# A change to a kernel

A Trainium2 kernel in Tile for eight cores. Each change is traced through the code before it is run; then its result is given, and at the end why.

## The inputs

From the reference program:

~~~python
kernel_name = 'mk_prb_d1_jaxref_r4_77c99b'
~~~

The reference program's inputs, by name, type and shape, before any split over the cores:

~~~text
L0_attn_x: bfloat16 [8, 512, 256]
L0_attn_Wqkv: bfloat16 [256, 768]
L0_attn_bqkv: bfloat16 [768]
L0_attn_Wout: bfloat16 [256, 256]
L0_attn_bout: bfloat16 [256]
L0_ffn_router_w: bfloat16 [256, 8]
L0_ffn_router_b: bfloat16 [8]
L0_ffn_w1: bfloat16 [8, 256, 1024]
L0_ffn_b1: bfloat16 [8, 1024]
L0_ffn_w2: bfloat16 [8, 1024, 256]
L0_ffn_b2: bfloat16 [8, 256]
~~~

## The kernel

This version passes the check below.

~~~python
import numpy as np
import concourse.bass as bass
import concourse.tile as tile
from concourse import mybir
from concourse.libnrt import (
    PhysicalAddress,
    get_dma_mask_from_physical,
    logical_to_physical_core_id,
)
from concourse.kernels.custom_comms.operand import DstId, remote_transfer
F32 = mybir.dt.float32
BF = mybir.dt.bfloat16
U32 = mybir.dt.uint32
AF = mybir.ActivationFunctionType
OP = mybir.AluOpType
AX = mybir.AxisListType
NE = 8
def input_shard_spec():
    return {"L0_attn_x": (("core_a", "core_b", "hbm"), None, None)}
def kernel(tc, ins, outs):
    nc = tc.nc
    x = ins["L0_attn_x"]
    wqkv, bqkv = ins["L0_attn_Wqkv"], ins["L0_attn_bqkv"]
    wout, bout = ins["L0_attn_Wout"], ins["L0_attn_bout"]
    rw, rb = ins["L0_ffn_router_w"], ins["L0_ffn_router_b"]
    w1, b1, w2, b2 = ins["L0_ffn_w1"], ins["L0_ffn_b1"], ins["L0_ffn_w2"], ins["L0_ffn_b2"]
    out = outs[0]
    p = np.arange(128)
    c64 = np.arange(64)
    maskLR = np.stack([c64[None, :] >= (p % 64)[:, None], c64[None, :] <= (p % 64)[:, None]], 1)
    hm = np.stack([(p % 32) // 16 == 0, (p % 32) // 16 == 1], 1)
    ones32 = (np.arange(32)[None, :] // 16) == (p // 64)[:, None]
    ident = np.eye(128)
    cf = np.concatenate(
        [maskLR.reshape(128, 128), hm, ones32, ident, np.tile(np.arange(8), (128, 1))], 1
    ).astype(np.float32)
    NCF = cf.shape[1]
    cf_d = nc.inline_tensor(cf)
    with tc.sbuf_pool(name="sb", bufs=1) as sb, tc.psum_pool(name="ps", bufs=1) as psp, tc.sbuf_pool(
        name="wk", bufs=2
    ) as wk, tc.sbuf_pool(name="wt", bufs=3) as wt:
        xt = sb.tile([128, 4, 256], BF, name="xt")
        nc.sync.dma_start(out=xt[:], in_=x[0].rearrange("(t p) d -> p t d", p=128))
        cft = sb.tile([128, NCF], F32, name="cft")
        nc.scalar.dma_start(out=cft[:], in_=cf_d[:])
        wq_s = sb.tile([128, 2, 768], BF, name="wq_s")
        nc.scalar.dma_start(out=wq_s[:], in_=wqkv[:, :].rearrange("(k p) n -> p k n", p=128))
        rw_s = sb.tile([128, 2, 8], BF, name="rw_s")
        nc.sync.dma_start(out=rw_s[:], in_=rw[:, :].rearrange("(k p) n -> p k n", p=128))
        bqk_s = sb.tile([128, 4], BF, name="bqk_s")
        nc.sync.dma_start(out=bqk_s[:], in_=bqkv[0:512].rearrange("(k p) -> p k", p=128))
        bvb_s = sb.tile([128, 256], BF, name="bvb_s")
        nc.sync.dma_start(out=bvb_s[:], in_=bqkv[512:768].unsqueeze(0).broadcast_to([128, 256]))
        rbb_s = sb.tile([128, 8], BF, name="rbb_s")
        nc.sync.dma_start(out=rbb_s[:], in_=rb[:].unsqueeze(0).broadcast_to([128, 8]))
        wo_s = sb.tile([128, 2, 256], BF, name="wo_s")
        nc.sync.dma_start(out=wo_s[:], in_=wout[:, :].rearrange("(k p) n -> p k n", p=128))
        b29 = sb.tile([9, 256], BF, name="b29")
        nc.sync.dma_start(out=b29[0:8, :], in_=b2[:, :])
        nc.sync.dma_start(out=b29[8:9, :], in_=bout[:].unsqueeze(0))
        b1r = sb.tile([64, 128], BF, name="b1r")
        nc.sync.dma_start(out=b1r[:], in_=b1[:, :].rearrange("e (c p) -> (e c) p", p=128))
        identb = sb.tile([128, 128], BF, name="identb")
        mlr = sb.tile([128, 2, 64], BF, name="mlr")
        on32 = sb.tile([128, 32], BF, name="on32")
        nc.vector.tensor_copy(mlr[:].rearrange("p a b -> p (a b)"), cft[:, 0:128])
        hmf = cft[:, 128:130]
        nc.vector.tensor_copy(on32[:], cft[:, 130:162])
        nc.vector.tensor_copy(identb[:], cft[:, 162:290])
        iota8 = cft[:, 290:298]
        bqkf = sb.tile([128, 4], F32, name="bqkf")
        nc.vector.tensor_copy(bqkf[:], bqk_s[:])
        kbm = sb.tile([128, 2, 2], F32, name="kbm")
        for m in range(2):
            nc.vector.tensor_scalar(kbm[:, m, :], hmf, bqkf[:, 2 + m : 3 + m], None, OP.mult)
        xn = sb.tile([128, 4, 256], BF, name="xn")
        st = sb.tile([128, 4, 6], F32, name="st")
        mv = sb.tile([128, 4, 2], F32, name="mv")
        rstd = sb.tile([128, 4], F32, name="rstd")
        epst = sb.tile([128, 1], F32, name="epst")
        nc.vector.memset(epst[:], 1e-5)
        for t in range(4):
            nc.vector.bn_stats(st[:, t, :], xt[:, t, :])
            nc.vector.bn_aggr(mv[:, t, :], st[:, t, :])
        nc.scalar.activation(rstd[:], mv[:, :, 1], AF.Ln, bias=epst[:])
        nc.scalar.activation(rstd[:], rstd[:], AF.Exp, scale=-0.5)
        for t in range(4):
            nc.vector.tensor_scalar(xn[:, t, :], xt[:, t, :], mv[:, t, 0:1], rstd[:, t : t + 1], OP.subtract, OP.mult)
        xnT = sb.tile([128, 2, 512], BF, name="xnT")
        for k in range(2):
            pt = psp.tile([128, 512], BF, name="pt", tag="a", bufs=2)
            for t in range(4):
                nc.tensor.transpose(pt[:, t * 128 : (t + 1) * 128], xn[:, t, k * 128 : (k + 1) * 128], identb[:])
            nc.vector.tensor_copy(xnT[:, k, :], pt[:])
        pl = psp.tile([128, 4, 8], F32, name="pl", tag="a", bufs=2)
        for t in range(4):
            for k in range(2):
                nc.tensor.matmul(pl[:, t, :], xnT[:, k, t * 128 : (t + 1) * 128], rw_s[:, k, :], start=(k == 0), stop=(k == 1))
        lg = sb.tile([128, 4, 8], F32, name="lg")
        nc.vector.tensor_tensor(lg[:], pl[:], rbb_s[:].unsqueeze(1).broadcast_to([128, 4, 8]), OP.add)
        mx = sb.tile([128, 4, 8], F32, name="mx")
        mi = sb.tile([128, 4, 8], U32, name="mi")
        for t in range(4):
            nc.vector.max(mx[:, t, :], lg[:, t, :])
            nc.vector.max_index(mi[:, t, :], mx[:, t, :], lg[:, t, :])
        mif = sb.tile([128, 4, 2], F32, name="mif")
        nc.vector.tensor_copy(mif[:], mi[:, :, 0:2])
        gd = sb.tile([128, 4], F32, name="gd")
        nc.vector.tensor_tensor(gd[:], mx[:, :, 1], mx[:, :, 0], OP.subtract)
        gt = sb.tile([128, 4], F32, name="gt")
        nc.scalar.activation(gt[:], gd[:], AF.Exp)
        g1 = sb.tile([128, 4, 2], F32, name="g1")
        gs = sb.tile([128, 4], F32, name="gs")
        nc.vector.tensor_scalar(gs[:], gt[:], 1.0, None, OP.add)
        nc.vector.reciprocal(g1[:, :, 0], gs[:])
        nc.vector.tensor_tensor(g1[:, :, 1], gt[:], g1[:, :, 0], OP.mult)
        oh = sb.tile([128, 4, 2, 8], F32, name="oh")
        for k in range(2):
            nc.vector.tensor_tensor(
                oh[:, :, k, :],
                iota8.unsqueeze(1).broadcast_to([128, 4, 8]),
                mif[:, :, k].unsqueeze(2).broadcast_to([128, 4, 8]),
                OP.is_equal,
            )
        G = sb.tile([128, 4, 9], F32, name="G")
        tmpg = sb.tile([128, 4, 8], F32, name="tmpg")
        nc.vector.tensor_tensor(tmpg[:], oh[:, :, 0, :], g1[:, :, 0].unsqueeze(2).broadcast_to([128, 4, 8]), OP.mult)
        nc.vector.tensor_tensor(G[:, :, 0:8], oh[:, :, 1, :], g1[:, :, 1].unsqueeze(2).broadcast_to([128, 4, 8]), OP.mult)
        nc.vector.tensor_tensor(G[:, :, 0:8], G[:, :, 0:8], tmpg[:], OP.add)
        nc.vector.memset(G[:, :, 8:9], 1.0)
        Gb = sb.tile([128, 4, 9], BF, name="Gb")
        nc.vector.tensor_copy(Gb[:], G[:])
        pg = psp.tile([9, 512], BF, name="pg", tag="a", bufs=2)
        for t in range(4):
            nc.tensor.transpose(pg[:, t * 128 : (t + 1) * 128], Gb[:, t, :], identb[:])
        GT = sb.tile([9, 512], BF, name="GT")
        nc.vector.tensor_copy(GT[:], pg[:])
        pb1 = psp.tile([128, 64], BF, name="pb1", tag="a", bufs=2)
        nc.tensor.transpose(pb1[:], b1r[:], identb[0:64, 0:64])
        b1T = sb.tile([128, 64], F32, name="b1T")
        nc.vector.tensor_copy(b1T[:], pb1[:])
        qT = sb.tile([128, 2, 512], BF, name="qT")
        Kbd = sb.tile([128, 2, 8, 2, 64], BF, name="Kbd")
        for m in range(2):
            pq = psp.tile([128, 512], F32, name="pq", tag="a", bufs=2)
            for k in range(2):
                nc.tensor.matmul(pq[:], wq_s[:, k, m * 128 : (m + 1) * 128], xnT[:, k, :], start=(k == 0), stop=(k == 1))
            nc.scalar.activation(qT[:, m, :], pq[:], AF.Identity, bias=bqkf[:, m : m + 1])
            pk = psp.tile([128, 512], F32, name="pk", tag="a", bufs=2)
            for k in range(2):
                nc.tensor.matmul(pk[:], wq_s[:, k, 256 + m * 128 : 256 + (m + 1) * 128], xnT[:, k, :], start=(k == 0), stop=(k == 1))
            for e in range(2):
                nc.vector.tensor_scalar(
                    Kbd[:, m, :, e, :],
                    pk[:].rearrange("p (b c) -> p b c", b=8),
                    hmf[:, e : e + 1],
                    kbm[:, m, e : e + 1],
                    OP.mult,
                    OP.add,
                )
        Vbd = sb.tile([128, 8, 8, 32], BF, name="Vbd")
        nc.gpsimd.memset(Vbd[:], 0.0)
        xnTd = sb.tile([128, 2, 8, 2, 64], BF, name="xnTd")
        for e in range(2):
            nc.gpsimd.tensor_copy(xnTd[:, :, :, e, :], xnT[:].rearrange("p k (b c) -> p k b c", c=64))
        for bb in range(4):
            pv = psp.tile([128, 2, 256], F32, name="pv", tag="a", bufs=2)
            for j in range(2):
                for k in range(2):
                    nc.tensor.matmul(pv[:, j, :], xnTd[:, k, 2 * bb + j, :, :], wq_s[:, k, 512:768], start=(k == 0), stop=(k == 1))
            for e in range(2):
                for j in range(2):
                    ps_ = slice(64 * e, 64 * e + 64)
                    nc.vector.tensor_tensor(
                        Vbd[ps_, 2 * bb + j, :, 16 * e : 16 * e + 16],
                        pv[ps_, j, :].rearrange("p (r e d) -> p r e d", e=2, d=16)[:, :, e, :],
                        bvb_s[ps_, :].rearrange("p (r e d) -> p r e d", e=2, d=16)[:, :, e, :],
                        OP.add,
                    )
        P = sb.tile([128, 2, 8, 4, 192], BF, name="P")
        nc.gpsimd.memset(P[:, :, 0, :, 0:64], 0.0)
        nc.gpsimd.memset(P[:, :, 7, :, 128:192], 0.0)
        aT = sb.tile([128, 2, 512], BF, name="aT")
        def win(kb):
            lo = 64 if kb == 0 else 0
            hi = 128 if kb == 7 else 192
            return lo, hi
        for m in range(2):
            num = psp.tile([128, 512], F32, name="num", tag="num")
            den = psp.tile([128, 512], F32, name="den", tag="den")
            for kc in range(4):
                for rr in range(2):
                    s_ = psp.tile([128, 2, 512], F32, name="s_", tag="s", bufs=2)
                    for r2 in range(2):
                        r = 2 * rr + r2
                        for j in range(2):
                            kb = 2 * kc + j
                            lo, hi = win(kb)
                            q0 = 64 * kb - 64 + lo
                            nc.tensor.matmul(
                                s_[:, r2, j * 192 + lo : j * 192 + hi],
                                Kbd[32 * r : 32 * r + 32, m, kb, :, :],
                                qT[32 * r : 32 * r + 32, m, q0 : q0 + hi - lo],
                                start=True,
                                stop=True,
                            )
                    if kc in (1, 2):
                        nc.scalar.activation(
                            P[:, m, 2 * kc : 2 * kc + 2, 2 * rr : 2 * rr + 2, :].rearrange("p b r c -> p r b c"),
                            s_[:, :, 0:384].rearrange("p r (b c) -> p r b c", b=2),
                            AF.Exp,
                            scale=0.25,
                        )
                    else:
                        for j in range(2):
                            kb = 2 * kc + j
                            lo, hi = win(kb)
                            nc.scalar.activation(
                                P[:, m, kb, 2 * rr : 2 * rr + 2, lo:hi],
                                s_[:, :, j * 192 + lo : j * 192 + hi],
                                AF.Exp,
                                scale=0.25,
                            )
                pm = P[:, m, 2 * kc : 2 * kc + 2, :, :].rearrange("p b r (s c) -> p (b r) s c", c=64)[:, :, 0:3:2, :]
                nc.vector.tensor_tensor(pm, pm, mlr[:].unsqueeze(1).broadcast_to([128, 8, 2, 64]), OP.mult)
                for j in range(2):
                    kb = 2 * kc + j
                    lo, hi = win(kb)
                    q0 = 64 * kb - 64 + lo
                    for dst, wsrc in ((num, None), (den, on32)):
                        for r in range(4):
                            nc.tensor.matmul(
                                dst[32 * r : 32 * r + 32, q0 : q0 + hi - lo],
                                Vbd[:, kb, 4 * m + r, :] if wsrc is None else on32[:],
                                P[:, m, kb, r, lo:hi],
                                start=(kb == 0),
                                stop=(kb == 7),
                                skip_group_check=True,
                                tile_position=(0, 32 * r),
                            )
            rec = wk.tile([128, 512], F32, name="rec")
            nc.vector.reciprocal(rec[:], den[:])
            nc.vector.tensor_tensor(aT[:, m, :], num[:], rec[:], OP.mult)
        acc = sb.tile([128, 4, 256], F32, name="acc")
        for t in range(4):
            po = psp.tile([128, 256], F32, name="po", tag="a", bufs=2)
            ts_ = slice(t * 128, (t + 1) * 128)
            for m in range(2):
                nc.tensor.matmul(po[:], aT[:, m, ts_], wo_s[:, m, :], start=(m == 0), stop=False)
            nc.tensor.matmul(po[:], GT[:, ts_], b29[:], start=False, stop=True)
            nc.vector.tensor_tensor(acc[:, t, :], po[:], xt[:, t, :], OP.add)
        for e in range(NE):
            w1t = wt.tile([128, 2, 1024], BF, name="w1t")
            nc.sync.dma_start(out=w1t[:], in_=w1[e].rearrange("(k p) h -> p k h", p=128))
            w2t = wt.tile([128, 8, 256], BF, name="w2t")
            nc.scalar.dma_start(out=w2t[:], in_=w2[e].rearrange("(c p) d -> p c d", p=128))
            hT = wk.tile([128, 8, 512], BF, name="hT")
            for c in range(8):
                ph = psp.tile([128, 512], F32, name="ph", tag="s", bufs=2)
                for k in range(2):
                    nc.tensor.matmul(ph[:], w1t[:, k, c * 128 : (c + 1) * 128], xnT[:, k, :], start=(k == 0), stop=(k == 1))
                nc.scalar.activation(hT[:, c, :], ph[:], AF.Relu, bias=b1T[:, e * 8 + c : e * 8 + c + 1])
            for t in range(4):
                py = psp.tile([128, 256], F32, name="py", tag="a", bufs=2)
                for c in range(8):
                    nc.tensor.matmul(py[:], hT[:, c, t * 128 : (t + 1) * 128], w2t[:, c, :], start=(c == 0), stop=(c == 7))
                nc.vector.scalar_tensor_tensor(acc[:, t, :], py[:], G[:, t, e : e + 1], acc[:, t, :], OP.mult, OP.add)
        mine = sb.tile([128, 4, 256], BF, name="mine")
        nc.vector.tensor_copy(mine[:], acc[:])
        every = sb.tile([128, 8, 1024], BF, name="every")
        gather_to_rank0(tc, out, every, mine)
def gather_to_rank0(tc, out, every, mine):
    nc = tc.nc
    ov = out[:, :, :].rearrange("r (t p) d -> p r t d", p=128)
    with tc.collective(replica_groups=[list(range(8))], shared_outs=[every[:]], sems=1) as cc:
        (sem,) = cc.sems
        for arm in tc.SwitchCoreId([mybir.EngineType.Pool, mybir.EngineType.SP], n=512):
            rank = arm.logical % 8
            dst = logical_to_physical_core_id((arm.logical - rank) % 128, arm.node_id_4, trn_type="TRN2")
            pa = PhysicalAddress.from_phys(dst)
            mask = get_dma_mask_from_physical(arm.pa.phys, dst)
            if rank != 0:
                cc.remote_dma_fused(
                    [
                        remote_transfer(
                            dst_ids=[DstId(rid=pa.rid, pnc=pa.pnc)],
                            dma_engine_mask=mask,
                            remote_sem=sem.sem,
                            src=mine[:].rearrange("p t d -> p (t d)"),
                            dst=every[:, rank, :],
                        )
                    ]
                )
            else:
                cc.wait_entry_barrier(synchronizes=[every[:]])
                total = 0
                for r in range(1, 8):
                    src = logical_to_physical_core_id((arm.logical + r) % 128, arm.node_id_4, trn_type="TRN2")
                    total += bin(get_dma_mask_from_physical(src, dst)).count("1")
                nc.sync.dma_start(out=ov[:, 0, :, :], in_=mine[:])
                cc.wait_inc(sem, total, acquire=[every[:]])
                nc.sync.dma_start(
                    out=ov[:, 1:8, :, :], in_=every[:, 1:8, :].rearrange("p r (t d) -> p r t d", t=4)
                )
~~~

## The check

Each version is built for the chip and then run in the instruction-level simulator with its race detector on. The run must end, and the outputs must be finite and agree with the reference within bounds. A version can fail by a data race, a semaphore race, a deadlock, NaN or inf, wrong values, a read of memory that it has not written, or a refusal by the build. The simulator fills memory that was never written with NaN and refuses most reads of bytes that still belong to an earlier tile. Tile gives a tile its slot at its first write; tiles of one tag take their slots in the order in which the code first writes them, while other ready work may be reordered; a deadlock over slots is found when the kernel is built.

## Change 1, to the kernel above

~~~diff
--- before.py
+++ after.py
@@ -11,10 +11,14 @@
 F32 = mybir.dt.float32
 BF = mybir.dt.bfloat16
 U32 = mybir.dt.uint32
+I32 = mybir.dt.int32
+F16 = mybir.dt.float16
 AF = mybir.ActivationFunctionType
 OP = mybir.AluOpType
 AX = mybir.AxisListType
+ET = mybir.EngineType
 NE = 8
+W = 256
 def input_shard_spec():
     return {"L0_attn_x": (("core_a", "core_b", "hbm"), None, None)}
 def kernel(tc, ins, outs):
@@ -30,49 +34,57 @@
     maskLR = np.stack([c64[None, :] >= (p % 64)[:, None], c64[None, :] <= (p % 64)[:, None]], 1)
     hm = np.stack([(p % 32) // 16 == 0, (p % 32) // 16 == 1], 1)
     ones32 = (np.arange(32)[None, :] // 16) == (p // 64)[:, None]
-    ident = np.eye(128)
-    cf = np.concatenate(
-        [maskLR.reshape(128, 128), hm, ones32, ident, np.tile(np.arange(8), (128, 1))], 1
-    ).astype(np.float32)
-    NCF = cf.shape[1]
-    cf_d = nc.inline_tensor(cf)
-    with tc.sbuf_pool(name="sb", bufs=1) as sb, tc.psum_pool(name="ps", bufs=1) as psp, tc.sbuf_pool(
-        name="wk", bufs=2
-    ) as wk, tc.sbuf_pool(name="wt", bufs=3) as wt:
+    tok = np.stack([p + 128 * t for t in range(4)], 1)
+    tabs = [
+        ("iota1", np.tile(np.arange(1, 513), (128, 1))),
+        ("iota0", np.tile(np.arange(512), (128, 1))),
+        ("tri", p[:, None] < p[None, :]),
+        ("ones", np.ones((128, 128))),
+        ("ident", np.eye(128)),
+        ("mlr", maskLR.reshape(128, 128)),
+        ("on32", ones32),
+        ("hm", hm),
+        ("iota8", np.tile(np.arange(8), (128, 1))),
+        ("tok", tok),
+    ]
+    off, o = {}, 0
+    for n_, a in tabs:
+        off[n_] = (o, o + a.shape[1])
+        o += a.shape[1]
+    ch_d = nc.inline_tensor(np.concatenate([a.astype(np.float16) for _, a in tabs], 1))
+    with tc.sbuf_pool(name="sb", bufs=1) as sb, tc.psum_pool(name="ps", bufs=1) as psp, tc.sbuf_pool(name="wk", bufs=2) as wk:
         xt = sb.tile([128, 4, 256], BF, name="xt")
-        nc.sync.dma_start(out=xt[:], in_=x[0].rearrange("(t p) d -> p t d", p=128))
-        cft = sb.tile([128, NCF], F32, name="cft")
-        nc.scalar.dma_start(out=cft[:], in_=cf_d[:])
+        nc.sync.dma_start(out=xt[:, 0:2, :], in_=x[0, 0:256].rearrange("(t p) d -> p t d", p=128))
+        nc.scalar.dma_start(out=xt[:, 2:4, :], in_=x[0, 256:512].rearrange("(t p) d -> p t d", p=128))
+        nc.scalar.preload_act_table_set("natural_log_exp_and_others")
         wq_s = sb.tile([128, 2, 768], BF, name="wq_s")
-        nc.scalar.dma_start(out=wq_s[:], in_=wqkv[:, :].rearrange("(k p) n -> p k n", p=128))
+        nc.sync.dma_start(out=wq_s[:], in_=wqkv[:, :].rearrange("(k p) n -> p k n", p=128))
+        cht = sb.tile([128, o], F16, name="cht")
+        nc.sync.dma_start(out=cht[:], in_=ch_d[:])
+        tab = {k: cht[:, a:b] for k, (a, b) in off.items()}
         rw_s = sb.tile([128, 2, 8], BF, name="rw_s")
         nc.sync.dma_start(out=rw_s[:], in_=rw[:, :].rearrange("(k p) n -> p k n", p=128))
-        bqk_s = sb.tile([128, 4], BF, name="bqk_s")
-        nc.sync.dma_start(out=bqk_s[:], in_=bqkv[0:512].rearrange("(k p) -> p k", p=128))
-        bvb_s = sb.tile([128, 256], BF, name="bvb_s")
-        nc.sync.dma_start(out=bvb_s[:], in_=bqkv[512:768].unsqueeze(0).broadcast_to([128, 256]))
         rbb_s = sb.tile([128, 8], BF, name="rbb_s")
         nc.sync.dma_start(out=rbb_s[:], in_=rb[:].unsqueeze(0).broadcast_to([128, 8]))
+        brow = sb.tile([70, 128], BF, name="brow")
+        nc.sync.dma_start(out=brow[0:6, :], in_=bqkv[:].rearrange("(c p) -> c p", p=128))
+        nc.sync.dma_start(out=brow[6:70, :], in_=b1[:, :].rearrange("e (c p) -> (e c) p", p=128))
         wo_s = sb.tile([128, 2, 256], BF, name="wo_s")
         nc.sync.dma_start(out=wo_s[:], in_=wout[:, :].rearrange("(k p) n -> p k n", p=128))
         b29 = sb.tile([9, 256], BF, name="b29")
-        nc.sync.dma_start(out=b29[0:8, :], in_=b2[:, :])
-        nc.sync.dma_start(out=b29[8:9, :], in_=bout[:].unsqueeze(0))
-        b1r = sb.tile([64, 128], BF, name="b1r")
-        nc.sync.dma_start(out=b1r[:], in_=b1[:, :].rearrange("e (c p) -> (e c) p", p=128))
-        identb = sb.tile([128, 128], BF, name="identb")
-        mlr = sb.tile([128, 2, 64], BF, name="mlr")
-        on32 = sb.tile([128, 32], BF, name="on32")
-        nc.vector.tensor_copy(mlr[:].rearrange("p a b -> p (a b)"), cft[:, 0:128])
-        hmf = cft[:, 128:130]
-        nc.vector.tensor_copy(on32[:], cft[:, 130:162])
-        nc.vector.tensor_copy(identb[:], cft[:, 162:290])
-        iota8 = cft[:, 290:298]
-        bqkf = sb.tile([128, 4], F32, name="bqkf")
-        nc.vector.tensor_copy(bqkf[:], bqk_s[:])
-        kbm = sb.tile([128, 2, 2], F32, name="kbm")
-        for m in range(2):
-            nc.vector.tensor_scalar(kbm[:, m, :], hmf, bqkf[:, 2 + m : 3 + m], None, OP.mult)
+        bo_s = sb.tile([1, 256], BF, name="bo_s")
+        nc.sync.dma_start(out=b29[1:9, :], in_=b2[:, :])
+        nc.sync.dma_start(out=bo_s[:], in_=bout[:].unsqueeze(0))
+        w1t = sb.tile([128, NE, 2, 1024], BF, name="w1t")
+        w2t = sb.tile([128, NE, 8, 256], BF, name="w2t")
+        for e in range(NE):
+            nc.sync.dma_start(out=w1t[:, e], in_=w1[e].rearrange("(k p) h -> p k h", p=128))
+            nc.sync.dma_start(out=w2t[:, e], in_=w2[e].rearrange("(c p) d -> p c d", p=128))
+        wz = sb.tile([128, 512], BF, name="wz")
+        nc.vector.memset(wz[:], 0.0)
+        pw = psp.tile([128, 512], F32, name="pw", tag="a", bufs=2)
+        for _ in range(11):
+            nc.tensor.matmul(pw[:], wz[:, 0:128], wz[:], start=True, stop=True)
         xn = sb.tile([128, 4, 256], BF, name="xn")
         st = sb.tile([128, 4, 6], F32, name="st")
         mv = sb.tile([128, 4, 2], F32, name="mv")
@@ -82,20 +94,42 @@
         for t in range(4):
             nc.vector.bn_stats(st[:, t, :], xt[:, t, :])
             nc.vector.bn_aggr(mv[:, t, :], st[:, t, :])
-        nc.scalar.activation(rstd[:], mv[:, :, 1], AF.Ln, bias=epst[:])
-        nc.scalar.activation(rstd[:], rstd[:], AF.Exp, scale=-0.5)
+            if t % 2:
+                u = slice(t - 1, t + 1)
+                nc.scalar.activation(rstd[:, u], mv[:, u, 1], AF.Ln, bias=epst[:])
+                nc.scalar.activation(rstd[:, u], rstd[:, u], AF.Exp, scale=-0.5)
         for t in range(4):
             nc.vector.tensor_scalar(xn[:, t, :], xt[:, t, :], mv[:, t, 0:1], rstd[:, t : t + 1], OP.subtract, OP.mult)
+        identb = sb.tile([128, 128], BF, name="identb")
+        nc.scalar.copy(identb[:], tab["ident"])
+        mlr = sb.tile([128, 2, 64], BF, name="mlr")
+        nc.gpsimd.tensor_copy(mlr[:].rearrange("p a b -> p (a b)"), tab["mlr"])
+        on32 = sb.tile([128, 32], BF, name="on32")
+        nc.gpsimd.tensor_copy(on32[:], tab["on32"])
+        hmf = sb.tile([128, 2], F32, name="hmf")
+        nc.gpsimd.tensor_copy(hmf[:], tab["hm"])
+        Vbd = sb.tile([128, 8, 8, 32], BF, name="Vbd")
+        nc.gpsimd.memset(Vbd[:], 0.0)
+        P = sb.tile([128, 2, 4, 8, 192], BF, name="P")
+        nc.gpsimd.memset(P[:, :, :, 0, 0:64], 0.0)
+        nc.gpsimd.memset(P[:, :, :, 7, 128:192], 0.0)
         xnT = sb.tile([128, 2, 512], BF, name="xnT")
         for k in range(2):
             pt = psp.tile([128, 512], BF, name="pt", tag="a", bufs=2)
             for t in range(4):
                 nc.tensor.transpose(pt[:, t * 128 : (t + 1) * 128], xn[:, t, k * 128 : (k + 1) * 128], identb[:])
-            nc.vector.tensor_copy(xnT[:, k, :], pt[:])
+            if k:
+                nc.scalar.copy(xnT[:, k, :], pt[:])
+            else:
+                nc.vector.tensor_copy(xnT[:, k, :], pt[:])
         pl = psp.tile([128, 4, 8], F32, name="pl", tag="a", bufs=2)
         for t in range(4):
             for k in range(2):
                 nc.tensor.matmul(pl[:, t, :], xnT[:, k, t * 128 : (t + 1) * 128], rw_s[:, k, :], start=(k == 0), stop=(k == 1))
+        bcol = sb.tile([128, 70], F32, name="bcol")
+        pb = psp.tile([128, 70], BF, name="pb", tag="a", bufs=2)
+        nc.tensor.transpose(pb[:], brow[:], identb[0:70, 0:70])
+        nc.scalar.copy(bcol[:], pb[:])
         lg = sb.tile([128, 4, 8], F32, name="lg")
         nc.vector.tensor_tensor(lg[:], pl[:], rbb_s[:].unsqueeze(1).broadcast_to([128, 4, 8]), OP.add)
         mx = sb.tile([128, 4, 8], F32, name="mx")
@@ -105,6 +139,26 @@
             nc.vector.max_index(mi[:, t, :], mx[:, t, :], lg[:, t, :])
         mif = sb.tile([128, 4, 2], F32, name="mif")
         nc.vector.tensor_copy(mif[:], mi[:, :, 0:2])
+        oh = sb.tile([128, 4, 2, 8], F32, name="oh")
+        for k in range(2):
+            nc.vector.tensor_tensor(
+                oh[:, :, k, :],
+                tab["iota8"].unsqueeze(1).broadcast_to([128, 4, 8]),
+                mif[:, :, k].unsqueeze(2).broadcast_to([128, 4, 8]),
+                OP.is_equal,
+            )
+        msk = sb.tile([128, 4, 8], F16, name="msk")
+        nc.vector.tensor_tensor(msk[:], oh[:, :, 0, :], oh[:, :, 1, :], OP.add)
+        pp = psp.tile([128, 5, 8], F32, name="pp", tag="a", bufs=2)
+        for t in range(5):
+            for u in range(min(t, 3) + 1):
+                nc.tensor.matmul(
+                    pp[:, t, :], tab["tri"] if u == t else tab["ones"], msk[:, u, :], start=(u == 0), stop=(u == min(t, 3))
+                )
+        R1 = sb.tile([128, 4, 8], F32, name="R1")
+        nc.vector.scalar_tensor_tensor(R1[:], pp[:, 0:4, :], 1.0, msk[:], OP.add, OP.mult)
+        cnt = sb.tile([128, 8], F32, name="cnt")
+        nc.vector.tensor_copy(cnt[:], pp[:, 4, :])
         gd = sb.tile([128, 4], F32, name="gd")
         nc.vector.tensor_tensor(gd[:], mx[:, :, 1], mx[:, :, 0], OP.subtract)
         gt = sb.tile([128, 4], F32, name="gt")
@@ -114,159 +168,303 @@
         nc.vector.tensor_scalar(gs[:], gt[:], 1.0, None, OP.add)
         nc.vector.reciprocal(g1[:, :, 0], gs[:])
         nc.vector.tensor_tensor(g1[:, :, 1], gt[:], g1[:, :, 0], OP.mult)
-        oh = sb.tile([128, 4, 2, 8], F32, name="oh")
+        G = sb.tile([128, 4, 8], F32, name="G")
+        nc.vector.tensor_tensor(oh[:], oh[:], g1[:].unsqueeze(3).broadcast_to([128, 4, 2, 8]), OP.mult)
+        nc.vector.tensor_tensor(G[:], oh[:, :, 0, :], oh[:, :, 1, :], OP.add)
+        info = sb.tile([128, 4, 8, 2], F16, name="info")
+        nc.vector.tensor_copy(info[:, :, :, 1], G[:])
+        nc.gpsimd.tensor_copy(info[:, :, :, 0], tab["tok"].unsqueeze(2).broadcast_to([128, 4, 8]))
+        Gb = sb.tile([128, 4, 9], BF, name="Gb")
+        nc.gpsimd.memset(Gb[:, :, 0:1], 1.0)
+        nc.gpsimd.tensor_copy(Gb[:, :, 1:9], G[:])
+        ri = sb.tile([128, 16], I32, name="ri")
+        nc.vector.tensor_scalar(ri[:, 0:8], cnt[:], 1.0, float(W), OP.max, OP.min)
+        rf = sb.tile([128, 8], F32, name="rf")
+        nc.vector.tensor_scalar(rf[:], cnt[:], 128.5, 255.0, OP.is_gt, OP.mult)
+        nc.vector.tensor_scalar(ri[:, 8:16], rf[:], 1.0, None, OP.add)
+        fo = sb.tile([128, 8], F32, name="fo")
+        nc.vector.tensor_scalar(fo[:], cnt[:], W + 0.5, None, OP.is_gt)
+        inc = sb.tile([128, 8], F32, name="inc")
+        on8 = sb.tile([128, 8], F32, name="on8")
+        nc.gpsimd.memset(on8[:], 1.0)
+        nc.vector.tensor_tensor_scan(inc[:], on8[:], fo[:], 0.0, OP.mult, OP.add)
+        sel = sb.tile([128, 3, 8], F32, name="sel")
+        for j in range(3):
+            nc.vector.scalar_tensor_tensor(sel[:, j, :], inc[:], float(j + 1), fo[:], OP.is_equal, OP.mult)
+        sn = sb.tile([128, 2, 3, 8], F32, name="sn")
+        nc.vector.tensor_tensor(sn[:, 0], sel[:], cnt[:].unsqueeze(1).broadcast_to([128, 3, 8]), OP.mult)
+        nc.vector.tensor_tensor(sn[:, 1], sel[:], tab["iota8"].unsqueeze(1).broadcast_to([128, 3, 8]), OP.mult)
+        snr = sb.tile([128, 2, 3], F32, name="snr")
+        nc.vector.tensor_reduce(snr[:], sn[:], AX.X, OP.add)
+        ro = sb.tile([128, 7], I32, name="ro")
+        nc.vector.tensor_scalar(ro[:, 0:3], snr[:, 0, :], -float(W), 1.0, OP.add, OP.max)
+        nc.vector.tensor_copy(ro[:, 3:6], snr[:, 1, :])
+        nc.vector.tensor_copy(ro[:, 6:7], inc[:, 7:8])
+        qT = sb.tile([128, 2, 512], BF, name="qT")
+        kT = sb.tile([128, 2, 512], BF, name="kT")
+        Kbd = sb.tile([128, 2, 8, 2, 64], BF, name="Kbd")
+        for m in range(2):
+            pk = psp.tile([128, 512], F32, name="pk", tag="a", bufs=2)
+            for k in range(2):
+                nc.tensor.matmul(pk[:], wq_s[:, k, 256 + m * 128 : 256 + (m + 1) * 128], xnT[:, k, :], start=(k == 0), stop=(k == 1))
+            nc.scalar.activation(kT[:, m, :], pk[:], AF.Identity, bias=bcol[:, 2 + m : 3 + m])
+            for e in range(2):
+                nc.vector.tensor_scalar(
+                    Kbd[:, m, :, e, :], kT[:, m, :].rearrange("p (b c) -> p b c", b=8), hmf[:, e : e + 1], None, OP.mult
+                )
+            pq = psp.tile([128, 512], F32, name="pq", tag="a", bufs=2)
+            for k in range(2):
+                nc.tensor.matmul(pq[:], wq_s[:, k, m * 128 : (m + 1) * 128], xnT[:, k, :], start=(k == 0), stop=(k == 1))
+            nc.scalar.activation(qT[:, m, :], pq[:], AF.Identity, bias=bcol[:, m : m + 1])
+        xnTd = sb.tile([128, 2, 8, 2, 64], BF, name="xnTd")
         for k in range(2):
-            nc.vector.tensor_tensor(
-                oh[:, :, k, :],
-                iota8.unsqueeze(1).broadcast_to([128, 4, 8]),
-                mif[:, :, k].unsqueeze(2).broadcast_to([128, 4, 8]),
-                OP.is_equal,
-            )
-        G = sb.tile([128, 4, 9], F32, name="G")
-        tmpg = sb.tile([128, 4, 8], F32, name="tmpg")
-        nc.vector.tensor_tensor(tmpg[:], oh[:, :, 0, :], g1[:, :, 0].unsqueeze(2).broadcast_to([128, 4, 8]), OP.mult)
-        nc.vector.tensor_tensor(G[:, :, 0:8], oh[:, :, 1, :], g1[:, :, 1].unsqueeze(2).broadcast_to([128, 4, 8]), OP.mult)
-        nc.vector.tensor_tensor(G[:, :, 0:8], G[:, :, 0:8], tmpg[:], OP.add)
-        nc.vector.memset(G[:, :, 8:9], 1.0)
-        Gb = sb.tile([128, 4, 9], BF, name="Gb")
-        nc.vector.tensor_copy(Gb[:], G[:])
+            for e in range(2):
+                nc.gpsimd.tensor_copy(xnTd[:, k, :, e, :], xnT[:, k, :].rearrange("p (b c) -> p b c", c=64))
+        for bb in range(4):
+            pv = psp.tile([128, 2, 256], F32, name="pv", tag="a", bufs=2)
+            for j in range(2):
+                kb = 2 * bb + j
+                for k in range(2):
+                    nc.tensor.matmul(
+                        pv[:, j, :],
+                        xnTd[:, k, kb, :, :],
+                        wq_s[:, k, 512:768],
+                        start=(k == 0),
+                        stop=(k == 1),
+                    )
+            for e in range(2):
+                ps_ = slice(64 * e, 64 * e + 64)
+                o_ = Vbd[ps_, 2 * bb : 2 * bb + 2, :, 16 * e : 16 * e + 16]
+                i_ = pv[ps_, :, :].rearrange("p j (r e d) -> p j r e d", e=2, d=16)[:, :, :, e, :]
+                if e:
+                    nc.scalar.copy(o_, i_)
+                else:
+                    nc.vector.tensor_copy(o_, i_)
+        bvb = sb.tile([128, 2], BF, name="bvb")
+        nc.gpsimd.tensor_copy(bvb[:], bcol[:, 4:6])
+        pbo = psp.tile([1, 256], F32, name="pbo", tag="a", bufs=2)
+        for k in range(2):
+            nc.tensor.matmul(pbo[:], bvb[:, k : k + 1], wo_s[:, k, :], start=(k == 0), stop=(k == 1))
+        nc.vector.tensor_tensor(b29[0:1, :], pbo[:], bo_s[:], OP.add)
         pg = psp.tile([9, 512], BF, name="pg", tag="a", bufs=2)
         for t in range(4):
             nc.tensor.transpose(pg[:, t * 128 : (t + 1) * 128], Gb[:, t, :], identb[:])
         GT = sb.tile([9, 512], BF, name="GT")
-        nc.vector.tensor_copy(GT[:], pg[:])
-        pb1 = psp.tile([128, 64], BF, name="pb1", tag="a", bufs=2)
-        nc.tensor.transpose(pb1[:], b1r[:], identb[0:64, 0:64])
-        b1T = sb.tile([128, 64], F32, name="b1T")
-        nc.vector.tensor_copy(b1T[:], pb1[:])
-        qT = sb.tile([128, 2, 512], BF, name="qT")
-        Kbd = sb.tile([128, 2, 8, 2, 64], BF, name="Kbd")
-        for m in range(2):
-            pq = psp.tile([128, 512], F32, name="pq", tag="a", bufs=2)
-            for k in range(2):
-                nc.tensor.matmul(pq[:], wq_s[:, k, m * 128 : (m + 1) * 128], xnT[:, k, :], start=(k == 0), stop=(k == 1))
-            nc.scalar.activation(qT[:, m, :], pq[:], AF.Identity, bias=bqkf[:, m : m + 1])
-            pk = psp.tile([128, 512], F32, name="pk", tag="a", bufs=2)
-            for k in range(2):
-                nc.tensor.matmul(pk[:], wq_s[:, k, 256 + m * 128 : 256 + (m + 1) * 128], xnT[:, k, :], start=(k == 0), stop=(k == 1))
-            for e in range(2):
-                nc.vector.tensor_scalar(
-                    Kbd[:, m, :, e, :],
-                    pk[:].rearrange("p (b c) -> p b c", b=8),
-                    hmf[:, e : e + 1],
-                    kbm[:, m, e : e + 1],
+        nc.scalar.copy(GT[:], pg[:])
+        aT = sb.tile([128, 2, 512], BF, name="aT")
+        with tc.psum_pool(name="pa", bufs=1) as pa:
+            def win(kb):
+                return (64 if kb == 0 else 0), (128 if kb == 7 else 192)
+            s4 = pa.tile([128, 4, 512], F32, name="s4")
+            num = pa.tile([128, 512], F32, name="num")
+            den = pa.tile([128, 512], F32, name="den")
+            def scores(m, kb):
+                lo, hi = win(kb)
+                q0 = 64 * kb - 64 + lo
+                b = 256 * (kb % 2)
+                for r in range(4):
+                    nc.tensor.matmul(
+                        s4[:, r, b + lo : b + hi],
+                        Kbd[32 * r : 32 * r + 32, m, kb, :, :],
+                        qT[32 * r : 32 * r + 32, m, q0 : q0 + hi - lo],
+                        start=True,
+                        stop=True,
+                    )
+            def probs(m, kb):
+                lo, hi = win(kb)
+                b = 256 * (kb % 2)
+                nc.scalar.activation(P[:, m, :, kb, lo:hi], s4[:, :, b + lo : b + hi], AF.Exp, scale=0.25)
+                pm = P[:, m, :, kb, :].rearrange("p r (s c) -> p r s c", c=64)[:, :, 0:3:2, :]
+                nc.vector.tensor_tensor(pm, pm, mlr[:].unsqueeze(1).broadcast_to([128, 4, 2, 64]), OP.mult)
+            def values(m, kb):
+                lo, hi = win(kb)
+                q0 = 64 * kb - 64 + lo
+                for dst in (num, den):
+                    for r in range(4):
+                        nc.tensor.matmul(
+                            dst[32 * r : 32 * r + 32, q0 : q0 + hi - lo],
+                            Vbd[:, kb, 4 * m + r, :] if dst is num else on32[:],
+                            P[:, m, r, kb, lo:hi],
+                            start=(kb == 0),
+                            stop=(kb == 7),
+                            skip_group_check=True,
+                            tile_position=(0, 32 * r),
+                        )
+            def divide(m):
+                rec = wk.tile([128, 512], F32, name="rec")
+                nc.scalar.activation(rec[:], den[:], AF.Ln)
+                nc.scalar.activation(rec[:], rec[:], AF.Exp, scale=-1.0)
+                nc.vector.tensor_tensor(aT[:, m, :], num[:], rec[:], OP.mult)
+            steps = [(m, kb) for m in range(2) for kb in range(8)]
+            for i in range(len(steps) + 1):
+                if i < len(steps):
+                    scores(*steps[i])
+                    probs(*steps[i])
+                if i:
+                    values(*steps[i - 1])
+                    if steps[i - 1][1] == 7:
+                        divide(steps[i - 1][0])
+            xe = sb.tile([128, NE, 2, W], BF, name="xe")
+            Pc = sb.tile([128, NE, 2, 512], BF, name="Pc")
+            si = sb.tile([128, NE, 2, 2], F32, name="si")
+            def onehot(dst, r1, base):
+                for t in range(4):
+                    nc.vector.tensor_scalar(dst[:, t, :], tab["iota1"][:, base : base + W], r1(t), None, OP.is_equal)
+            def shaped(ap, sr):
+                return ap if sr is None else ap.shape_from_register(sr)
+            def gather(dst, oh_, eng, sr):
+                px = psp.tile([128, 2, W], F32, name="px", tag="a", bufs=2)
+                for k in range(2):
+                    for t in range(4):
+                        nc.tensor.matmul(
+                            shaped(px[:, k, :], sr if t else None),
+                            xn[:, t, k * 128 : (k + 1) * 128],
+                            shaped(oh_[:, t, :], sr if t else None),
+                            start=(t == 0),
+                            stop=(t == 3),
+                        )
+                if eng is nc.scalar:
+                    eng.copy(dst, px[:])
+                else:
+                    eng.tensor_copy(dst, px[:])
+            def combine_matrix(pc, si_, oh_, info_):
+                psi = psp.tile([128, 2, 2], F32, name="psi", tag="a", bufs=2)
+                for i in range(2):
+                    for t in range(4):
+                        nc.tensor.matmul(psi[:, i, :], oh_[:, t, i * 128 : (i + 1) * 128], info_(t), start=(t == 0), stop=(t == 3))
+                nc.vector.tensor_copy(si_, psi[:])
+                for i in range(2):
+                    nc.vector.tensor_scalar(pc[:, i, :], tab["iota0"], si_[:, i, 0:1], si_[:, i, 1:2], OP.is_equal, OP.mult)
+            srs = []
+            for e in range(NE):
+                n_e = nc.tensor.value_load(ri[0:1, e : e + 1], min_val=1, max_val=W)
+                sra = nc.tensor.shape_register(2 * e)
+                nc.tensor.move_shape([sra], [[(1, n_e)]])
+                srs.append(sra)
+                oo = wk.tile([128, 4, W], BF, name="oo", bufs=4)
+                onehot(oo, lambda t: R1[:, t, e : e + 1], 0)
+                gather(xe[:, e], oo, nc.scalar if e % 2 else nc.vector, sra)
+                combine_matrix(Pc[:, e], si[:, e], oo, lambda t: info[:, t, e, :])
+        with tc.psum_pool(name="pf", bufs=1, reuse_waits="tile") as pf:
+            phs = [pf.tile([128, 512], F32, name=f"ph{i}") for i in range(4)]
+            pout = pf.tile([128, 4, 256], F32, name="pout")
+            for t in range(4):
+                nc.tensor.matmul(pout[:, t, :], GT[:, t * 128 : (t + 1) * 128], b29[:], start=(t % 2 == 0), stop=False, skip_group_check=True)
+            def expert(e, xe_, pc, w1e, w2e, bias, sra, srb, py):
+                hT = wk.tile([128, 8, W], BF, name="hT", bufs=3)
+                for c in range(8):
+                    ph = phs[c % 4][:, 0:W]
+                    for k in range(2):
+                        s_ = None if e == 0 and k == 0 and c < 4 else sra
+                        nc.tensor.matmul(shaped(ph, s_), w1e(k, c), shaped(xe_[:, k, :], s_), start=(k == 0), stop=(k == 1))
+                    if c % 2:
+                        nc.scalar.activation(hT[:, c, :], ph, AF.Relu, bias=bias(c))
+                    else:
+                        nc.vector.tensor_scalar(hT[:, c, :], ph, bias(c), 0.0, OP.add, OP.max)
+                for i in range(2):
+                    for c in range(8):
+                        nc.tensor.matmul(
+                            shaped(py[:, i, :], srb if i else None),
+                            hT[:, c, i * 128 : (i + 1) * 128],
+                            shaped(w2e(c), srb if i else None),
+                            start=(c == 0),
+                            stop=(c == 7),
+                        )
+                ys = wk.tile([128, 2, 256], BF, name="ys")
+                if e is None or e % 2:
+                    nc.vector.tensor_copy(ys[:], py[:])
+                else:
+                    nc.scalar.copy(ys[:], py[:])
+                for t in range(4):
+                    for i in range(2):
+                        nc.tensor.matmul(
+                            shaped(pout[:, t, :], srb if i else None),
+                            pc[:, i, t * 128 : (t + 1) * 128],
+                            shaped(ys[:, i, :], srb if i else None),
+                            start=False,
+                            stop=False,
+                            skip_group_check=True,
+                        )
+            pys = [psp.tile([128, 2, 256], F32, name=f"py{i}", tag="a", bufs=2) for i in range(2)]
+            for e in range(NE):
+                sra, srb = srs[e], None
+                if e > 1:
+                    m_e = nc.tensor.value_load(ri[0:1, 8 + e : 9 + e], min_val=1, max_val=256)
+                    srb = nc.tensor.shape_register(2 * e + 1)
+                    nc.tensor.move_shape([srb], [[(1, m_e)]])
+                expert(
+                    e,
+                    xe[:, e],
+                    Pc[:, e],
+                    lambda k, c: w1t[:, e, k, c * 128 : (c + 1) * 128],
+                    lambda c: w2t[:, e, c, :],
+                    lambda c: bcol[:, 6 + 8 * e + c : 7 + 8 * e + c],
+                    sra,
+                    srb,
+                    pys[e % 2],
+                )
+            for t in range(4):
+                for m in range(2):
+                    nc.tensor.matmul(
+                        pout[:, t, :], aT[:, m, t * 128 : (t + 1) * 128], wo_s[:, m, :], start=False, stop=False, skip_group_check=True
+                    )
+            def prepare(j):
+                tm = wk.tile([128, 4, 8], F32, name="tm")
+                rj = wk.tile([128, 4], F32, name="rj")
+                ij = wk.tile([128, 4, 2], F16, name="ij")
+                sj = sel[:, j, :].unsqueeze(1).broadcast_to([128, 4, 8])
+                nc.vector.tensor_tensor(tm[:], R1[:], sj, OP.mult)
+                nc.vector.tensor_reduce(rj[:], tm[:], AX.X, OP.add)
+                tg = wk.tile([128, 4, 8], F32, name="tg")
+                gj = wk.tile([128, 4], F32, name="gj")
+                nc.vector.tensor_tensor(tg[:], G[:], sj, OP.mult)
+                nc.vector.tensor_reduce(gj[:], tg[:], AX.X, OP.add)
+                nc.vector.tensor_copy(ij[:, :, 1], gj[:])
+                nc.vector.tensor_copy(ij[:, :, 0], tab["tok"])
+                bj = wk.tile([128, 8], F32, name="bj")
+                be = wk.tile([128, 8, 8], F32, name="be")
+                nc.vector.tensor_tensor(
+                    be[:],
+                    bcol[:, 6:70].rearrange("p (e c) -> p c e", c=8),
+                    sel[:, j, :].unsqueeze(1).broadcast_to([128, 8, 8]),
                     OP.mult,
-                    OP.add,
-                )
-        Vbd = sb.tile([128, 8, 8, 32], BF, name="Vbd")
-        nc.gpsimd.memset(Vbd[:], 0.0)
-        xnTd = sb.tile([128, 2, 8, 2, 64], BF, name="xnTd")
-        for e in range(2):
-            nc.gpsimd.tensor_copy(xnTd[:, :, :, e, :], xnT[:].rearrange("p k (b c) -> p k b c", c=64))
-        for bb in range(4):
-            pv = psp.tile([128, 2, 256], F32, name="pv", tag="a", bufs=2)
-            for j in range(2):
-                for k in range(2):
-                    nc.tensor.matmul(pv[:, j, :], xnTd[:, k, 2 * bb + j, :, :], wq_s[:, k, 512:768], start=(k == 0), stop=(k == 1))
-            for e in range(2):
-                for j in range(2):
-                    ps_ = slice(64 * e, 64 * e + 64)
-                    nc.vector.tensor_tensor(
-                        Vbd[ps_, 2 * bb + j, :, 16 * e : 16 * e + 16],
-                        pv[ps_, j, :].rearrange("p (r e d) -> p r e d", e=2, d=16)[:, :, e, :],
-                        bvb_s[ps_, :].rearrange("p (r e d) -> p r e d", e=2, d=16)[:, :, e, :],
-                        OP.add,
-                    )
-        P = sb.tile([128, 2, 8, 4, 192], BF, name="P")
-        nc.gpsimd.memset(P[:, :, 0, :, 0:64], 0.0)
-        nc.gpsimd.memset(P[:, :, 7, :, 128:192], 0.0)
-        aT = sb.tile([128, 2, 512], BF, name="aT")
-        def win(kb):
-            lo = 64 if kb == 0 else 0
-            hi = 128 if kb == 7 else 192
-            return lo, hi
-        for m in range(2):
-            num = psp.tile([128, 512], F32, name="num", tag="num")
-            den = psp.tile([128, 512], F32, name="den", tag="den")
-            for kc in range(4):
-                for rr in range(2):
-                    s_ = psp.tile([128, 2, 512], F32, name="s_", tag="s", bufs=2)
-                    for r2 in range(2):
-                        r = 2 * rr + r2
-                        for j in range(2):
-                            kb = 2 * kc + j
-                            lo, hi = win(kb)
-                            q0 = 64 * kb - 64 + lo
-                            nc.tensor.matmul(
-                                s_[:, r2, j * 192 + lo : j * 192 + hi],
-                                Kbd[32 * r : 32 * r + 32, m, kb, :, :],
-                                qT[32 * r : 32 * r + 32, m, q0 : q0 + hi - lo],
-                                start=True,
-                                stop=True,
-                            )
-                    if kc in (1, 2):
-                        nc.scalar.activation(
-                            P[:, m, 2 * kc : 2 * kc + 2, 2 * rr : 2 * rr + 2, :].rearrange("p b r c -> p r b c"),
-                            s_[:, :, 0:384].rearrange("p r (b c) -> p r b c", b=2),
-                            AF.Exp,
-                            scale=0.25,
-                        )
-                    else:
-                        for j in range(2):
-                            kb = 2 * kc + j
-                            lo, hi = win(kb)
-                            nc.scalar.activation(
-                                P[:, m, kb, 2 * rr : 2 * rr + 2, lo:hi],
-                                s_[:, :, j * 192 + lo : j * 192 + hi],
-                                AF.Exp,
-                                scale=0.25,
-                            )
-                pm = P[:, m, 2 * kc : 2 * kc + 2, :, :].rearrange("p b r (s c) -> p (b r) s c", c=64)[:, :, 0:3:2, :]
-                nc.vector.tensor_tensor(pm, pm, mlr[:].unsqueeze(1).broadcast_to([128, 8, 2, 64]), OP.mult)
-                for j in range(2):
-                    kb = 2 * kc + j
-                    lo, hi = win(kb)
-                    q0 = 64 * kb - 64 + lo
-                    for dst, wsrc in ((num, None), (den, on32)):
-                        for r in range(4):
-                            nc.tensor.matmul(
-                                dst[32 * r : 32 * r + 32, q0 : q0 + hi - lo],
-                                Vbd[:, kb, 4 * m + r, :] if wsrc is None else on32[:],
-                                P[:, m, kb, r, lo:hi],
-                                start=(kb == 0),
-                                stop=(kb == 7),
-                                skip_group_check=True,
-                                tile_position=(0, 32 * r),
-                            )
-            rec = wk.tile([128, 512], F32, name="rec")
-            nc.vector.reciprocal(rec[:], den[:])
-            nc.vector.tensor_tensor(aT[:, m, :], num[:], rec[:], OP.mult)
-        acc = sb.tile([128, 4, 256], F32, name="acc")
+                )
+                nc.vector.tensor_reduce(bj[:], be[:], AX.X, OP.add)
+                oo = wk.tile([128, 4, W], BF, name="oo", bufs=4)
+                onehot(oo, lambda t: rj[:, t : t + 1], W)
+                xo = wk.tile([128, 2, W], BF, name="xo")
+                gather(xo[:], oo, nc.scalar, None)
+                po_ = wk.tile([128, 2, 512], BF, name="po_")
+                so = wk.tile([128, 2, 2], F32, name="so")
+                combine_matrix(po_, so, oo, lambda t: ij[:, t, :])
+                return xo, po_, bj
+            def overflow(j, xo, po_, bj):
+                n_j = nc.tensor.value_load(ro[0:1, j : j + 1], min_val=1, max_val=W)
+                e_j = nc.tensor.value_load(ro[0:1, 3 + j : 4 + j], min_val=0, max_val=7)
+                sra = nc.tensor.shape_register(0)
+                nc.tensor.move_shape([sra], [[(1, n_j)]])
+                expert(
+                    None,
+                    xo,
+                    po_,
+                    lambda k, c: w1t[:, bass.ds(e_j, 1), k, c * 128 : (c + 1) * 128].rearrange("p a b -> p (a b)"),
+                    lambda c: w2t[:, bass.ds(e_j, 1), c, :].rearrange("p a b -> p (a b)"),
+                    lambda c: bj[:, c : c + 1],
+                    sra,
+                    None,
+                    psp.tile([128, 2, 256], F32, name="pyo", tag="a", bufs=2),
+                )
+            pre = prepare(0)
+            nov = nc.values_load(ro[0:1, 6:7], engines=(ET.PE, ET.Activation, ET.DVE), min_val=0, max_val=3)
+            with tc.If(nov > 0):
+                overflow(0, *pre)
+                with tc.If(nov > 1):
+                    overflow(1, *prepare(1))
+                    with tc.If(nov > 2):
+                        overflow(2, *prepare(2))
+        mine = sb.tile([128, 4, 256], BF, name="mine")
         for t in range(4):
-            po = psp.tile([128, 256], F32, name="po", tag="a", bufs=2)
-            ts_ = slice(t * 128, (t + 1) * 128)
-            for m in range(2):
-                nc.tensor.matmul(po[:], aT[:, m, ts_], wo_s[:, m, :], start=(m == 0), stop=False)
-            nc.tensor.matmul(po[:], GT[:, ts_], b29[:], start=False, stop=True)
-            nc.vector.tensor_tensor(acc[:, t, :], po[:], xt[:, t, :], OP.add)
-        for e in range(NE):
-            w1t = wt.tile([128, 2, 1024], BF, name="w1t")
-            nc.sync.dma_start(out=w1t[:], in_=w1[e].rearrange("(k p) h -> p k h", p=128))
-            w2t = wt.tile([128, 8, 256], BF, name="w2t")
-            nc.scalar.dma_start(out=w2t[:], in_=w2[e].rearrange("(c p) d -> p c d", p=128))
-            hT = wk.tile([128, 8, 512], BF, name="hT")
-            for c in range(8):
-                ph = psp.tile([128, 512], F32, name="ph", tag="s", bufs=2)
-                for k in range(2):
-                    nc.tensor.matmul(ph[:], w1t[:, k, c * 128 : (c + 1) * 128], xnT[:, k, :], start=(k == 0), stop=(k == 1))
-                nc.scalar.activation(hT[:, c, :], ph[:], AF.Relu, bias=b1T[:, e * 8 + c : e * 8 + c + 1])
-            for t in range(4):
-                py = psp.tile([128, 256], F32, name="py", tag="a", bufs=2)
-                for c in range(8):
-                    nc.tensor.matmul(py[:], hT[:, c, t * 128 : (t + 1) * 128], w2t[:, c, :], start=(c == 0), stop=(c == 7))
-                nc.vector.scalar_tensor_tensor(acc[:, t, :], py[:], G[:, t, e : e + 1], acc[:, t, :], OP.mult, OP.add)
-        mine = sb.tile([128, 4, 256], BF, name="mine")
-        nc.vector.tensor_copy(mine[:], acc[:])
+            nc.vector.tensor_tensor(mine[:, t, :], pout[:, t, :], xt[:, t, :], OP.add)
         every = sb.tile([128, 8, 1024], BF, name="every")
         gather_to_rank0(tc, out, every, mine)
 def gather_to_rank0(tc, out, every, mine):
~~~

### Trace

1. The diff, in order.
   - Constants: an f16 table `cht` replaces `cft`, with `iota1`, `iota0`, `tri`, `ones` and `tok` added.
   - Loads: `xt` is split over two queues; `brow` [70,128] holds the bias rows; `b29` puts its bias row first; all expert weights sit in `w1t`/`w2t`.
   - Warm-up: 11 matmuls into `pw`, tag "a".
   - Routing: ranks `R1`, counts `cnt`, registers `ri`/`ro`, `sel`.
   - Attention: `Kbd` now goes through `kT`, the V bias is folded into `b29`, and pool `pa` holds `s4`, `num`, `den`.
   - Experts: gather, FFN at W=256, combine into `pout` (pool `pf`), an overflow path under `tc.If`.
   - Tail: `mine` from `pout` plus `xt`.

2. PSUM space. Tag "a" has 2 bufs of one bank each. `pa` holds 4 + 1 + 1 = 6 banks, total 8. `pf` holds four `phs` banks and `pout`, 4*256*4 = 4096 B = 2 banks, again 6. The pools are sequential, so 8 of 8 banks are in use at each stage.

3. SBUF space, bytes per partition.
   - `w1t` and `w2t` 65536, `P` 2*4*8*192*2 = 24576, `Pc` 16384, `every` 16384, `xe` 8192.
   - `Vbd`, `Kbd`, `xnTd` 12288; `xt`, `xn`, `xnT`, `qT`, `kT`, `aT`, `mine` 14336.
   - `wq_s` 3072, `cht` 1582*2 = 3164, `wo_s`, `wz`, `GT` 3072, `b29` and `bo_s` 1024.
   - These sum to 168028. The `wk` large tiles: `hT` 12288, `oo` 8192, `rec` 4096, `po_` 4096, `xo` 2048, `ys` 2048 = 32768.
   - Small tiles add about 4.5 KB, so about 205300 B against roughly 208 KiB = 212992. The margin is over 7 KB, so space suffices.

4. Ranks. `tri[k,m]` is k<m, so with `tri` stationary, row m sums the selected tokens before m. For t=0 only u=0 (`tri`); for t=2, u=0,1 are `ones` and u=2 is `tri`; for t=4, u=0..3 are all `ones`, giving the total. Each group in `pp` ends before the next `start` clears the bank's bits. The Trainium skill's page on PSUM says only bits are cleared, not data, so finished columns stay. `R1` is rank+1, or 0 for an unselected token.

5. Overflow bookkeeping. 512 tokens with top-2 give 1024 slots; four experts above 256 would need 1028, so at most 3 overflow and `max_val=3` holds. The scan with `on8` is a running sum of `fo`; `sel[:, j]` picks the (j+1)-th such expert. Overflow ranks run 257..512, and `tab["iota1"][:, base : base + W]` with base 256 covers exactly those values.

6. Bias folding. `brow` rows 0..5 are the QKV bias and 6..69 are b1, so columns 0,1 / 2,3 / 4,5 / 6+8e+c of `bcol` match their uses. Softmax weights sum to one after `divide`, so V bias can pass through Wout as `pbo`. `Gb[:, :, 0:1]` is 1.0 and `b29[0:1, :]` is that row; `b29[1:9]` meets the gates. The orders agree.

7. Attention PSUM. kb=0 writes columns 64..191 of bank r, kb=1 writes 256..447, kb=7 writes 256..383. Row tile r always writes bank r, so no two row tiles share a bank. Does ACT read one half while PE writes the other half of that bank? Both are accesses to tile `s4`, and Tile orders two engines on one bank of a tensor. In `num`, kb=0 starts over q 0..127; kb=1 adds on 0..127 and overwrites 128..191, whose bits are clear. `P` edges at kb=0 and kb=7 are memset before the mask multiply reads them.

8. Tag "a" order: `pw`, `pt`, `pt`, `pl`, `pb`, `pp`, `pk`, `pq`, ..., `pv`, `pbo`, `pg`, then `px`, `psi` per expert, then the two `pys`. `pp` needs `msk`, which needs `lg`, which frees `pl`; no predecessor needs a successor. `pys` hold the two slots, `py0` through expert 6 and `py1` through expert 7; the overflow `px` comes only after them in the code, so no slot cycle shows.

9. Dynamic gather. For t=0 `shaped(..., None)` writes all 256 columns of `px`; t=1..3 add only n_e columns. Columns at or past min(cnt,256) have zero one-hots, so nothing is lost and the whole copy reads written data.

10. Could `ph` be read unwritten? At e=0, c=0..3, k=0 the full 256 columns are written (`s_ = None if e == 0 and k == 0 and c < 4 else sra`); each of four banks is filled. Later chunks write n_e columns and the activation reads 256, the rest being finite leftovers. They reach slots whose rows in `Pc` are zero, since `si` is 0 there: the product is finite times zero. No NaN arises.

11. The same question for `py[:, 1, :]`. With cnt ≤ 128, `srb` is 1 column, yet `ys` copies all 256. Experts 0 and 1 have `srb = None`, filling both `pys` fully, so for e=2..7 the remainder is old finite data. The combine then uses `shaped(ys[:, i, :], srb)` against zero rows. With cnt ≥ 129 the width is 256. This is closed by `if e > 1`.

12. `pout`: t=0 starts bank 0, t=1 overwrites on clear bits; t=2 and t=3 likewise for bank 1. All later matmuls, the 1-column ones included, use `start=False` and accumulate, queued behind these on PE.

13. Overflow block. `nov` is loaded on PE, Activation and DVE, and the body issues only to those: the `gather` copy on scalar, the `ys` copy on vector because e is None, `value_load` on tensor. Shape register 0 is rewritten after expert 0's uses, which precede it on PE. `pyo` is written full in both halves. Third `xo`/`po_` tiles need slots from `prepare(0)`, whose last readers sit in `overflow(0)`, before the inner If. How releases behave across If edges is not printed.

14. Operand legality. GpSimd touches only SBUF (`bcol`, `xnT`, `G`, `cht`). DVE ops take at most one PSUM input. `oh_` bf16 against `info` f16 mixes two 16-bit dtypes in one matmul; the Trainium skill does not forbid it. Token numbers to 511 are exact in f16, and f16 gates lose little.

15. `mine` reads `pout` after `with ... pf` has closed. Does anything take those banks in between? No PSUM tile is first written after it, and a tile's release depends on all its accessors, so the bytes are intact. Whether the builder objects to the late access is not shown.

16. Weighing: arithmetic, bits, slots and initial fills close. The riskiest new access is the full copy of partially written `py`, closed by the full-width experts 0 and 1; unprinted builder behaviour in steps 13 to 15 is the residual doubt. The forecast is a pass.

Verdict before the run: it passes the check (chance of passing: 71 in 100).

### Result

The version deadlocked.

~~~text
concourse.bass_interp.DeadlockException: Deadlock detected!
Tile bj_1567 (needed by I-1555, BassTileConditionalBlock from kernel.py::461) is waiting for a slot of tag 'bj' (without tag= or offset=, a tile's tag is its name) of pool 'wk' (bufs=2); only 1 of that tag's slots is held (by bj_1435), but this control-flow block can't start until as many are free as its body uses.
If the tiles on a line above must be live at the same time, raise bufs= for their tag or give some of them another tag.
Core 0 deadlocked waiting for tile slot bj_1567 (space=SB, bytes=4096, tag=Some("bj_wk_102")) in instruction I-1555
~~~

## Trying a fix

The message says that the conditional block cannot start: it wants slots of tag `bj` for its body, and `bj_1435` holds one of the two. `pre = prepare(0)` writes a `bj` before the outer `tc.If(nov > 0)`; its readers are in `overflow(0, *pre)` inside that block. The nested bodies write two more through `prepare(1)` and `prepare(2)`. Tile schedules an If as one unit, so the first tile is freed only after the block, which waits for two free slots: 1 + 2 = 3 against `bufs=2`. Change 1 set this off with `pre = prepare(0)` outside the If. `xo` and `po_` live in the same way. This repair supplies a third slot for each of the three tags and keeps `prepare(0)` ahead of the branch. The other tiles of `prepare(0)` have their last readers before the block.

~~~diff
--- before.py
+++ after.py
@@ -422,5 +422,5 @@
                 nc.vector.tensor_copy(ij[:, :, 1], gj[:])
                 nc.vector.tensor_copy(ij[:, :, 0], tab["tok"])
-                bj = wk.tile([128, 8], F32, name="bj")
+                bj = wk.tile([128, 8], F32, name="bj", bufs=3)
                 be = wk.tile([128, 8, 8], F32, name="be")
                 nc.vector.tensor_tensor(
@@ -433,7 +433,7 @@
                 oo = wk.tile([128, 4, W], BF, name="oo", bufs=4)
                 onehot(oo, lambda t: rj[:, t : t + 1], W)
-                xo = wk.tile([128, 2, W], BF, name="xo")
+                xo = wk.tile([128, 2, W], BF, name="xo", bufs=3)
                 gather(xo[:], oo, nc.scalar, None)
-                po_ = wk.tile([128, 2, 512], BF, name="po_")
+                po_ = wk.tile([128, 2, 512], BF, name="po_", bufs=3)
                 so = wk.tile([128, 2, 2], F32, name="so")
                 combine_matrix(po_, so, oo, lambda t: ij[:, t, :])
~~~

With three slots, the tile of `prepare(0)` holds one and two stay free for the nested bodies, in all three tags. The cost is 32 + 1024 + 2048 = 3104 bytes per partition, which the margin of over 7 KB covers. `ys` is written three times in the body with two slots, but none is held from outside. The remaining risk is a race or wrong value in the run, which this build failure hid. Chance of passing: 77 in 100.

The patched version passed the check.

The run confirms that a third slot for `bj`, `xo` and `po_` together lets the kernel be built and pass, though not on a chip; no tag was tested alone. The patch cures the fault and gives up 3104 bytes per partition. The cause's "freed only after the block, which waits" blurs two blocks: line 461 is the inner `with tc.If(nov > 1):`. Calling `prepare(0)` inside the outer `If` is another place, untested.

## Why change 1 failed

What decides here is in the message: this control-flow block, as the message puts it, can't start until as many slots of the tag are free as its body uses. The block that waits is the inner one. The last header of the change, `+168,303`, ends the hunk at line 470, so line 461 is `with tc.If(nov > 1):`. Its body, with the third `If` nested in it, wants two slots of the tag.

The reads in `overflow(0, *pre)` stand before that block in the code, yet the message still counts their tile as held. They lie inside `with tc.If(nov > 0):`, and the tile was written outside it. For the inner block the count is thus two wanted and 2 - 1 = 1 free; three slots leave 3 - 1 = 2.

Before the change the kernel had no `tc.If` and no tile written ahead of one.

On a chip. The build stops while the instructions are being ordered, so no program exists and nothing reaches a chip.

The trace in hindsight. Step 13 went wrong: "Third `xo`/`po_` tiles need slots from `prepare(0)`, whose last readers sit in `overflow(0)`, before the inner If." It took the slot of a tile written before the `If` to be given back inside it, as in straight code, and left `bj` out. That a Tile `If` is scheduled as a discrete unit should have prompted a count per tag of tiles live from outside and slots that the body uses, against `bufs`. `return xo, po_, bj` names the three tiles that outlive `prepare`.

Step 13 then put the release across `If` edges down as not printed, though the count could be made. Step 8 looked for slot cycles in PSUM tag "a" alone, and of the `wk` tags only `xo` and `po_` were looked at, in step 13. Step 16's claim that slots close is therefore false. The byte sums of step 3 recount correctly, and its margin is what pays for the extra slots of the patched version.

To carry over. Where a change adds a Tile `If` whose body allocates from a tag that also has a tile written before the block and read inside it, count that tile plus the slots of the tag that the body uses, nested blocks included, against `bufs`. Do this for each tile that the helper returns.
